# A change to a kernel

A Trainium2 kernel in raw Bass. Each change is traced through the code before it is run; then its result is given, and at the end why.

## The inputs

The reference program's inputs, by name, type and shape:

~~~text
L0_attn_x: float32 [2, 512, 512]
L0_attn_wq: float32 [512, 4096]
L0_attn_wk: float32 [512, 1024]
L0_attn_wv: float32 [512, 1024]
L0_attn_wo: float32 [4096, 512]
L0_ffn_gate_w: int32 [512, 1792]
L0_ffn_gate_z: int32 [4, 1792]
L0_ffn_gate_s: float32 [4, 1792]
L0_ffn_up_w: int32 [512, 1792]
L0_ffn_up_z: int32 [4, 1792]
L0_ffn_up_s: float32 [4, 1792]
L0_ffn_down_w: int32 [1792, 512]
L0_ffn_down_z: int32 [14, 512]
L0_ffn_down_s: float32 [14, 512]
~~~

## The kernel

This version passes the check below. Parts that the changes do not touch are left out, as marked.

~~~python
from contextlib import ExitStack
import numpy as np
import concourse.bass as bass
from concourse import mybir
F32 = mybir.dt.float32
F32R = mybir.dt.float32r
I32 = mybir.dt.int32
ALU = mybir.AluOpType
ACT = mybir.ActivationFunctionType
P = 128
BATCH, SEQ, HID = 2, 512, 512
TOK = BATCH * SEQ
KT = HID // P
TT = TOK // P
QB = SEQ // P
NKV, GQ = 8, 4
INTER = 1792
NI = INTER // P
PAIRS = NI // 2
EPS = 1e-5
MASKED = -3.0e38
def wait(eng, sem, count):
    if isinstance(count, int) and count <= 0:
        return
    eng.wait_ge(sem, count)
# ... lines 26 to 29 left out
class Shared:
# ... lines 31 to 33 left out
    def __init__(self, nc, ctx):
        sb = lambda name, shape, dt=F32: ctx.enter_context(nc.sbuf_tensor(name, shape, dt))
        sem = lambda name: ctx.enter_context(nc.semaphore(name))
        self.ident = sb("ident_sb", [P, P])
        self.xt_hi = sb("xt_hi", [P, KT, TOK], F32R)
        self.xt_lo = sb("xt_lo", [P, KT, TOK], F32R)
        self.y = sb("y", [P, TT, HID])
# ... lines 41 to 45 left out
        self.ps = ctx.enter_context(nc.psum_tensor("ps", [P, 8, 512], F32))
# ... lines 47 to 50 left out
        self.w_split = sem("ffn_w_split")
# ... lines 52 to 60 left out
    def gate_up(self, pe, e, kind, ks=range(KT)):
        ii, hf = ORDER[e]
        s, cols = FfnWeights.slot_of(kind, ii), slice(hf * 512, (hf + 1) * 512)
        for k in ks:
            last = three_passes(pe, self.ps[:, 2 * (e % 2) + kind, :], (self.w_hi[:, s, k, :], self.w_lo[:, s, k, :]),
                                (self.xt_hi[:, k, cols], self.xt_lo[:, k, cols]), k == 0, k == KT - 1)
        if ks[-1] == KT - 1:
            last.then_inc(self.gu_ready, 1)
    def silu(self, act, n, e):
        act.wait_ge(self.gu_ready, n * 8 + (2 * e + 1))
        wait(act, self.mid_done, n * 4 + (e - 1))
        act.activation(self.tables[:, e % 2, :], self.ps[:, 2 * (e % 2) + GATE, :], ACT.Silu).then_inc(self.silu_done, 1)
    def middle(self, dve, n, e):
        dve.wait_ge(self.gu_ready, n * 8 + (2 * e + 2))
        dve.wait_ge(self.silu_done, n * 4 + (e + 1))
        dve.tensor_tensor(self.kept[:, e % 2, :], self.tables[:, e % 2, :], self.ps[:, 2 * (e % 2) + UP, :],
                          ALU.mult).then_inc(self.mid_done, 1)
GATE, UP, DOWN = 0, 1, 2
ORDER = [(0, 0), (0, 1), (1, 0), (1, 1)]
FIRST = [(GATE, 0), (UP, 0)]
IN_BODY = [(GATE, 1, 0), (UP, 1, 0), (DOWN, 0, 0), (GATE, 0, 1), (UP, 0, 1), (DOWN, 1, 0)]
BESIDE = [(0,), (1,), (2, 3), (4, 5)]
EARLY = 3
# ... lines 84 to 90 stand in the diff
    @staticmethod
    def slot_of(kind, ii):
        return 4 + ii if kind == DOWN else 2 * ii + kind
    @staticmethod
    def index(n, at):
        return n * 6 + (2 + at)
    @staticmethod
    def piece(at):
        return FIRST[at + 2] if at < 0 else IN_BODY[at][:2]
    @staticmethod
    def ring_slot(at):
        return (2 + at) % Shared.RING
    def load(self, eng, n, at, kind, ii, pair):
        sh, s = self.sh, self.ring_slot(at)
        wait(eng, sh.w_split, self.index(n, at) - sh.RING + 1)
        self.fetch(eng, s, kind, 2 * pair + ii)
    def fetch(self, eng, s, kind, blk):
        sh = self.sh
        gate_w, gate_z, gate_s, up_w, up_z, up_s, down_w, down_z, down_s = self.weights
        to_w, to_z, to_s = sh.raw(s)
        cols = slice(blk * P, (blk + 1) * P)
        if kind == DOWN:
            spread = lambda t: t[blk:blk + 1, :].rearrange("a c -> (a c)").partition_broadcast(P)
            eng.dma_start(to_w, down_w[cols, :]).then_inc(sh.raw_in[s], 16)
            eng.dma_start(to_z, spread(down_z)).then_inc(sh.raw_in[s], 16)
            eng.dma_start(to_s, spread(down_s)).then_inc(sh.raw_in[s], 16)
        else:
            w, z, sc = (gate_w, gate_z, gate_s) if kind == GATE else (up_w, up_z, up_s)
            cut = lambda t: t.rearrange("p (k c) -> p k c", k=KT)
            eng.dma_start(cut(to_w), w[:, cols].rearrange("(k p) c -> p k c", p=P)).then_inc(sh.raw_in[s], 16)
            eng.dma_start(cut(to_z), z[:, cols].partition_broadcast(P)).then_inc(sh.raw_in[s], 16)
            eng.dma_start(cut(to_s), sc[:, cols].partition_broadcast(P)).then_inc(sh.raw_in[s], 16)
    def dequantise(self, dve, n, at):
        sh, s, q = self.sh, self.ring_slot(at), at % Shared.DQ
        k = self.index(n, at)
        w, z, sc = sh.raw(s)
        dve.wait_ge(sh.raw_in[s], (n * 2 + ((2 + at) // sh.RING + 1)) * 48)
        wait(dve, sh.w_split, k - sh.DQ + 1)
# ... lines 129 to 131 left out
    def load_next(self, eng, k, kind, blk):
        sh, s = self.sh, k % Shared.RING
        wait(eng, sh.scaled, k - sh.RING + 1)
        self.fetch(eng, s, kind, SEVEN_FROM * 2 + blk)
    def down_target(self, n, ii):
        s = ii if n >= SEVEN_FROM and n % 2 == 0 else 4 + ii
# ... lines 138 to 141 left out
    def hi(self, act, n, at, kind, ii):
        act.wait_ge(self.sh.scaled, self.index(n, at) + 1)
        act.activation(self.target(kind, ii)[0], self.sh.dq(at % Shared.DQ), ACT.Copy).then_inc(self.sh.w_hi_done, 1)
    def lo(self, pool, n, at, kind, ii):
        hi, lo = self.target(kind, ii)
        pool.wait_ge(self.sh.w_hi_done, self.index(n, at) + 1)
        pool.tensor_tensor(lo, self.sh.dq(at % Shared.DQ), hi.bitcast(F32), ALU.subtract).then_inc(self.sh.w_split, 1)
SEVEN_FROM = 2
BLOCKS = 2 * (PAIRS - SEVEN_FROM)
U1, U2, G2, S1, S2, S3, S4 = range(7)
T1, T2, T3, T4 = range(4)
class Seven:
    A, B, C = (0, 3), 1, 2
    DONE_P1, DONE_P2, DONE_P5, DONE_P6, DONE_P7, DONE_P4, DONE_P3 = range(1, 8)
    ROW_UP, ROW_DOWN = 10, 9
    def __init__(self, nc, sh, fw, sb, sem):
        self.sh, self.fw = sh, fw
        with ExitStack() as over:
            self.tokens = over.enter_context(nc.sbuf_tensor("tokens", [P, 8, 512], F32))
            self.t = over.enter_context(nc.sbuf_tensor("t_parts", [P, 4, 2, 512], F32))
        self.w_hi = sb("seven_hi", [P, 2, 7, 2, P], F32R)
        self.w_lo = sb("seven_lo", [P, 2, 7, 2, P], F32R)
        self.s = sb("s_parts", [P, 4, 2 * P])
        self.t_hi = sb("t_hi", [P, 4, 2, 512], F32R)
        self.t_lo = sb("t_lo", [P, 4, 2, 512], F32R)
# ... lines 167 to 173 stand in the diff
        self.s_made = sem("s_made")
        self.s_hi_done = sem("s_hi_done")
        self.s_split = sem("s_split")
        self.made = sem("made")
        self.copied = sem("copied")
        self.added = sem("added")
        self.seven_silu = sem("seven_silu")
        self.seven_mid = sem("seven_mid")
# ... lines 182 to 190 stand in the diff
    def bank(self, i):
# ... lines 192 to 206 stand in the diff
        dve.tensor_tensor(t[:, T2, :], x[:, 3, :], t[:, T1, :], ALU.subtract).then_inc(self.t_made, 1)
        dve.wait_ge(self.t_made, 4 * kt + 3)
        dve.tensor_tensor(t[:, T4, :], x[:, 2, :], t[:, T2, :], ALU.subtract).then_inc(self.t_made, 1)
    def t_hi_parts(self, act, kt):
        act.wait_ge(self.t_made, 4 * kt + 4)
        for i in range(4):
            act.activation(self.t_hi[:, i, kt, :], self.t[:, i, kt, :], ACT.Copy).then_inc(self.t_hi_done, 1)
    def t_lo_parts(self, pool, kt):
        for i in range(4):
            pool.wait_ge(self.t_hi_done, 4 * kt + i + 1)
            pool.tensor_tensor(self.t_lo[:, i, kt, :], self.t[:, i, kt, :],
                               self.t_hi[:, i, kt, :].bitcast(F32), ALU.subtract).then_inc(self.t_split, 1)
    def dequantise(self, dve, blk, kind):
        sh, k = self.sh, self.index_of(blk, kind)
# ... lines 221 to 231 stand in the diff
    def part(self, w, blk, first, last):
# ... lines 233 to 238 stand in the diff
    def hi_gate(self, act, blk):
        act.wait_ge(self.sh.scaled, self.index_of(blk, GATE) + 1)
        act.activation(self.part(self.w_hi, blk, G2, G2), self.row(GATE)[:, 256:512], ACT.Copy).then_inc(self.sh.w_hi_done, 1)
    def hi_s(self, act, blk, i):
        act.wait_ge(self.s_made, 4 * blk + 3 + i)
        act.activation(self.part(self.w_hi, blk, S1 + 2 * i, S2 + 2 * i),
                       self.s[:, 2 * i:2 * i + 2, :].rearrange("p m c -> p (m c)"), ACT.Copy).then_inc(self.s_hi_done, 1)
    def hi_down(self, act, blk):
        act.wait_ge(self.sh.scaled, self.index_of(blk, DOWN) + 1)
        n, ii = SEVEN_FROM + blk // 2, blk % 2
        act.activation(self.fw.down_target(n, ii)[0], self.row(DOWN), ACT.Copy).then_inc(self.sh.w_hi_done, 1)
    def split(self, pool, blk, first, last, value, done):
        pool.tensor_tensor(self.part(self.w_lo, blk, first, last), value,
                           self.part(self.w_hi, blk, first, last).bitcast(F32), ALU.subtract).then_inc(done, 1)
# ... lines 253 to 265 stand in the diff
        pool.tensor_tensor(s[:, 1, :], s[:, 0, :], up[:, upper], ALU.subtract).then_inc(self.s_made, 1)
        pool.wait_ge(self.s_made, 4 * blk + 3)
        pool.tensor_tensor(s[:, 3, :], up[:, lower], s[:, 1, :], ALU.subtract).then_inc(self.s_made, 1)
        pool.wait_ge(sh.w_hi_done, self.index_of(blk, GATE) + 1)
        self.split(pool, blk, G2, G2, gate[:, lower], self.s_split)
        for i, done in enumerate((self.s_split, sh.w_split)):
            pool.wait_ge(self.s_hi_done, 2 * blk + i + 1)
            self.split(pool, blk, S1 + 2 * i, S2 + 2 * i, s[:, 2 * i:2 * i + 2, :].rearrange("p m c -> p (m c)"), done)
    def lo_down(self, pool, blk):
        k = self.index_of(blk, DOWN)
        hi, lo = self.fw.down_target(SEVEN_FROM + blk // 2, blk % 2)
        pool.wait_ge(self.sh.w_hi_done, k + 1)
        pool.tensor_tensor(lo, self.row(DOWN), hi.bitcast(F32), ALU.subtract).then_inc(self.sh.w_split, 1)
    def product(self, pe, blk, which, bank, first, token_parts):
        for kt in range(2):
            hi, lo = token_parts(kt)
            last = three_passes(pe, self.bank(bank), [w[:, blk % 2, which, kt, :] for w in (self.w_hi, self.w_lo)],
                                (hi, lo), first and kt == 0, kt == 1, grown=not first)
        last.then_inc(self.made, 1)
    def b_of(self, row, col):
        cols = slice(col * 512, (col + 1) * 512)
        return lambda kt: (self.sh.xt_hi[:, 2 * row + kt, cols], self.sh.xt_lo[:, 2 * row + kt, cols])
    def t_of(self, i):
        return lambda kt: (self.t_hi[:, i, kt, :], self.t_lo[:, i, kt, :])
    def products(self, pe, blk, downs):
        sh, a = self.sh, self.A[blk % 2]
        pe.wait_ge(sh.w_split, self.index_of(blk, UP) + 1)
        if blk >= 2:
            pe.wait_ge(self.seven_silu, 2 * blk - 2)
        elif blk == 0:
            pe.wait_ge(sh.silu_done, (SEVEN_FROM - 1) * 4 + 3)
        else:
            pe.wait_ge(sh.mid_done, (SEVEN_FROM - 1) * 4 + 4)
        self.product(pe, blk, U1, a, True, self.b_of(0, 0))
        if blk:
            pe.wait_ge(self.seven_mid, 2 * blk - 1)
        else:
            pe.wait_ge(sh.mid_done, (SEVEN_FROM - 1) * 4 + 3)
        self.product(pe, blk, U2, self.B, True, self.b_of(1, 0))
        if blk:
            pe.wait_ge(self.seven_mid, 2 * blk)
        else:
            pe.wait_ge(sh.silu_done, (SEVEN_FROM - 1) * 4 + 4)
            pe.wait_ge(self.t_split, 8)
        pe.wait_ge(self.s_split, 2 * blk + 2)
# ... lines 311 to 325 stand in the diff
        act.activation(self.copies[:, i, :], self.bank(self.A[blk % 2]), ACT.Copy).then_inc(self.copied, 1)
    def add_up1(self, dve, blk):
        dve.wait_ge(self.made, 7 * blk + self.DONE_P2)
        dve.wait_ge(self.copied, 3 * blk + 1)
        dve.tensor_tensor(self.bank(self.B), self.bank(self.B), self.copies[:, 0, :], ALU.add).then_inc(self.added, 1)
    def add_gate2(self, dve, blk):
        dve.wait_ge(self.copied, 3 * blk + 3)
        wait(dve, self.seven_silu, 2 * blk - 1)
        dve.tensor_tensor(self.gate2[:, :], self.bank(self.C), self.copies[:, 2, :], ALU.add).then_inc(self.added, 1)
    def add_up2(self, dve, blk):
        dve.wait_ge(self.made, 7 * blk + self.DONE_P3)
        dve.tensor_tensor(self.bank(self.C), self.bank(self.C), self.copies[:, 1, :], ALU.add).then_inc(self.added, 1)
    def silu_gate2(self, act, blk):
        act.wait_ge(self.added, 3 * blk + 2)
        wait(act, self.seven_mid, 2 * blk)
        act.activation(self.sh.tables[:, 1, :], self.gate2[:, :], ACT.Silu).then_inc(self.seven_silu, 1)
    def silu_gate1(self, act, blk):
        act.wait_ge(self.made, 7 * blk + self.DONE_P4)
        wait(act, self.seven_mid, 2 * blk - 1)
        act.activation(self.sh.tables[:, 0, :], self.bank(self.A[blk % 2]), ACT.Silu).then_inc(self.seven_silu, 1)
    def middle(self, dve, blk, hf, mid_split):
        n, ii = SEVEN_FROM + blk // 2, blk % 2
# ... lines 348 to 350 left out
        dve.tensor_tensor(self.sh.kept[:, hf, :], self.sh.tables[:, hf, :], self.bank(self.C if hf else self.B),
                          ALU.mult).then_inc(self.seven_mid, 1)
def ffn_block(nc, sh, fw, x, out):
    gu_ready = sh.gu_ready
    with ExitStack() as ctx:
        sb = lambda name, shape, dt=F32: ctx.enter_context(nc.sbuf_tensor(name, shape, dt))
        sem = lambda name: ctx.enter_context(nc.semaphore(name))
# ... lines 358 to 360 left out
        acc = sb("ffn_acc", [P, TT, HID])
        sv = Seven(nc, sh, fw, sb, sem)
        res = sv.tokens
        ps = sh.ps
        ps_down = ps[:, 4:8, :]
# ... lines 366 to 369 left out
        mid_split = sem("mid_split")
        down_ready = sem("down_ready")
        acc_done = sem("acc_done")
        res_in = sem("res_in")
        gate_done = sem("gate_done")
        gated = sem("gated")
        last_gated = sem("last_gated")
        last_joined = sem("last_joined")
        joined = sem("joined")
        stored = sem("stored")
        block = ctx.enter_context(nc.Block())
# ... lines 381 to 390 stand in the diff
                for e in range(4):
                    for at, kind, ii, ahead in pieces(n, e):
# ... lines 393 to 399 stand in the diff
                fw.load_next(sp, sv.index_of(blk, DOWN), DOWN, blk)
            sp.wait_ge(sv.made, 7 * BLOCKS)
            sp.dma_start(res[:, :, :], x.rearrange("(t p) h -> p t h", p=P)).then_inc(res_in, 16)
            for t in range(TT):
                if t == TT - 1:
                    break
                sp.wait_ge(joined, t + 1)
                sp.dma_start(out[t * P:(t + 1) * P, :], res[:, t, :]).then_inc(stored, 16)
            for i, half in enumerate(HALVES):
                sp.wait_ge(last_joined, i + 1)
                sp.dma_start(out[(TT - 1) * P:TT * P, half], res[:, TT - 1, half]).then_inc(stored, 16)
            sp.wait_ge(stored, 16 * (TT + 1))
        @block.tensor
        def _(pe):
            def gate_up(n, e):
                ii = ORDER[e][0]
                for kind in (GATE, UP):
                    wait(pe, sh.w_split, (fw.index(n, kind) if ii else fw.index(n, kind - 3)) + 1)
                    if kind == GATE:
                        wait(pe, silu_done, n * 4 + (e - 1))
                    else:
                        wait(pe, mid_done, n * 4 + (e - 1))
                    sh.gate_up(pe, e, kind)
            def down(after, t, last=False, cols=slice(0, HID), bank=None):
                bank = t if bank is None else bank
# ... lines 425 to 431 stand in the diff
                                        [w[:, cols] for w in fw.down_target(after - 1, ii)], ii == 0, ii == 1)
                done.then_inc(down_ready, 1)
            for n in range(SEVEN_FROM):
                for e in range(EARLY_PRODUCTS if n == 0 else 0, 4):
                    gate_up(n, e)
                    if n and e < 2:
                        for t in range(4 * e, 4 * e + 4):
                            down(n, t)
            for blk in range(BLOCKS):
                def downs(which):
                    for t in which:
                        down(SEVEN_FROM + blk // 2, 4 * (blk % 2) + t)
                sv.products(pe, blk, downs)
            for t in range(TT - 1):
                down(PAIRS, t, True)
            for i, half in enumerate(HALVES):
                down(PAIRS, TT - 1, True, half, TT - 1 + i)
        @block.scalar
        def _(act):
            def hi_of_mid(n, ii, hf):
                if n < SEVEN_FROM:
                    act.wait_ge(mid_done, n * 4 + (2 * ii + hf + 1))
                else:
                    act.wait_ge(sv.seven_mid, 2 * (2 * (n - SEVEN_FROM) + ii) + hf + 1)
                before = (n - 1) * TT if (ii, hf) == (0, 1) else (n - 1) * TT + (TT // 2 if hf == 0 else TT)
                wait(act, down_ready, before)
                act.activation(mid_hi[:, place(n, ii, hf), :], mid[:, hf, :], ACT.Copy).then_inc(mid_hi_done, 1)
            for n in range(SEVEN_FROM):
                for e in range(4):
                    split = pieces(n, e)
                    for at, kind, ii, _ahead in split[:1]:
                        fw.hi(act, n, at, kind, ii)
                    if n or e >= EARLY_MIDDLES:
                        sh.silu(act, n, e)
                    for at, kind, ii, _ahead in split[1:]:
                        fw.hi(act, n, at, kind, ii)
                    if n == SEVEN_FROM - 1:
                        for blk, kind in seven_beside(e):
                            if kind == UP:
                                sv.hi_up(act, blk)
                            elif kind == GATE:
                                sv.hi_gate(act, blk)
                                sv.hi_s(act, blk, 0)
                                sv.hi_s(act, blk, 1)
# ... lines 476 to 484 stand in the diff
                if blk:
                    hi_of_mid(n, ii, 0)
                if blk < BLOCKS:
                    sv.copy(act, blk, 0)
                if blk:
                    hi_of_mid(n, ii, 1)
                if blk == BLOCKS:
                    break
                if more:
                    sv.hi_up(act, blk + 1)
                sv.copy(act, blk, 1)
                if more:
                    sv.hi_gate(act, blk + 1)
                    sv.hi_s(act, blk + 1, 0)
                sv.copy(act, blk, 2)
                if more:
                    sv.hi_s(act, blk + 1, 1)
                sv.hi_down(act, blk)
# ... lines 503 to 513 stand in the diff
        def _(pool):
            def split_mid(n, ii, hf):
                pool.wait_ge(mid_hi_done, n * 4 + (2 * ii + hf + 1))
# ... lines 517 to 528 stand in the diff
                                sv.lo_up_and_gate(pool, blk)
# ... lines 530 to 538 stand in the diff
                if blk:
                    split_mid(n, ii, 0)
                    split_mid(n, ii, 1)
                if blk + 1 < BLOCKS:
                    sv.lo_up_and_gate(pool, blk + 1)
                if blk < BLOCKS:
                    sv.lo_down(pool, blk)
            for t in range(TT - 1):
                if t == 0:
                    pool.wait_ge(res_in, 16)
                pool.wait_ge(gated, t + 1)
                pool.tensor_tensor(res[:, t, :], acc[:, t, :], res[:, t, :], ALU.add).then_inc(joined, 1)
        @block.vector
# ... lines 552 to 558 stand in the diff
            dve.wait_ge(sh.y_ready, NKV * TT)
            dve.tensor_tensor(sh.y[:, TT - 1, :], ps[:, 7, :], sh.y[:, TT - 1, :], ALU.add)
            for n in range(SEVEN_FROM):
# ... lines 562 to 567 stand in the diff
                    if n or e >= EARLY_MIDDLES:
                        wait(dve, mid_split, n * 4 + (e - 1))
                        sh.middle(dve, n, e)
# ... lines 571 to 580 stand in the diff
                    sv.middle(dve, blk - 1, 0, mid_split)
# ... lines 582 to 587 stand in the diff
                sv.add_up1(dve, blk)
                if more:
                    sv.dequantise(dve, blk + 1, GATE)
                accumulate(n, 4 * ii)
# ... lines 592 to 599 stand in the diff
                    gate(t - 1)
            t = TT - 1
            for i, half in enumerate(HALVES):
                dve.wait_ge(down_ready, PAIRS * TT + i)
                dve.tensor_tensor(acc[:, t, half], ps_down[:, (t + i) % 4, half], acc[:, t, half], ALU.add).then_inc(acc_done, 1)
                if i == 0:
                    gate(t - 1)
            dve.wait_ge(res_in, 16)
            for i, half in enumerate(HALVES):
                dve.wait_ge(gate_done, t + i + 1)
                dve.tensor_tensor(gate_of(t + i)[:, half], gate_of(t + i)[:, half], sh.y[:, t, half], ALU.mult).then_inc(last_gated, 1)
            for i, half in enumerate(HALVES):
                dve.wait_ge(last_gated, i + 1)
                dve.tensor_tensor(res[:, t, half], gate_of(t + i)[:, half], res[:, t, half], ALU.add).then_inc(last_joined, 1)
def attention_block(nc, sh, fw, x, wq, wk, wv, wo, cos_in, sin_in, causal_in, keep_in, ident_in):
    K_, Q_, V_, WO_ = 0, 1, 5, 6
# ... lines 616 to 618 left out
    ident, xt_hi, xt_lo, y, w_hi, w_lo = sh.ident, sh.xt_hi, sh.xt_lo, sh.y, sh.w_hi, sh.w_lo
# ... lines 620 to 627 left out
    with ExitStack() as ctx:
        sb = lambda name, shape, dt=F32: ctx.enter_context(nc.sbuf_tensor(name, shape, dt))
        sem = lambda name: ctx.enter_context(nc.semaphore(name))
# ... lines 631 to 653 left out
        stats = sb("stats", [P, TT, 6])
        mv = sb("mv", [P, TT, 2])
        var, root, r0, r2, corr, rstd = (sb(name, [P, TT]) for name in ("var", "root", "r0", "r2", "corr", "rstd"))
# ... lines 657 to 664 left out
        x_in = [sem(f"x_in{t}") for t in range(TT)]
# ... lines 666 to 680 left out
        w_split = sem("w_split")
# ... lines 682 to 706 left out
        def over_heads(eng, body):
            body(0, False)
            with eng.Fori(1, NKV - 1) as g:
# ... lines 710 to 715 left out
        def load_weight(eng, g, p):
            s = p % RING
            wait(eng, w_split, g * NPIECE + (p - RING + 1))
# ... lines 719 to 725 left out
            eng.dma_start(dst, src).then_inc(raw_in[s], 16)
# ... lines 727 to 736 left out
        def weight_lo(pool, g, p):
            pool.wait_ge(w_hi_done, g * NPIECE + (p + 1))
            hi, lo = split_target(g, p)
            pool.tensor_tensor(lo, raw[p % RING][:, :], hi.bitcast(F32), ALU.subtract).then_inc(w_split, 1)
# ... lines 741 to 748 left out
        def after(g, b, j):
# ... lines 750 to 754 left out
        BANK = ((0, 1, 2, 0, 1, 2, 0), (1, 2, 0, 1, 2, 0, 1))
        FREE = ((-1, 0, -2), (-2, -1, 0))
        bank = lambda b, k: ps_proj[:, BANK[b][k], :]
        GROUP = TT // 2
        @block.sync
        def _(sp):
            def load_x(tiles):
                for t in tiles:
                    sp.dma_start(xin[:, t, :], x[t * P:(t + 1) * P, :]).then_inc(x_in[t], 16)
            load_x(range(0, GROUP, 2))
            for p in range(2):
                load_weight(sp, 0, p)
            load_x(range(GROUP, TT, 2))
            sp.dma_start(cos[:, :], cos_in).then_inc(table_in, 16)
            sp.dma_start(sin[:, :], sin_in).then_inc(table_in, 16)
            sp.dma_start(causal[:, :], causal_in).then_inc(table_in, 16)
            sp.dma_start(keep[:, :, :], keep_in).then_inc(table_in, 16)
            for p in range(2, NPIECE):
                load_weight(sp, 0, p)
            def body(g, last):
                if not last:
                    for p in range(NPIECE):
                        load_weight(sp, g + 1, p)
            over_heads(sp, body)
            sp.wait_ge(w_split, NKV * NPIECE)
            for at in range(-2, 0):
                fw.load(sp, 0, at, *FIRST[at + 2], 0)
            for at, (kind, ii, pair) in enumerate(IN_BODY[:EARLY_LOADS]):
                fw.load(sp, 0, at, kind, ii, pair)
        @block.tensor
        def _(pe):
            def project(g, unit, b, k):
                wait(pe, w_split, g * NPIECE + (k + 1))
                wait(pe, proj_drained, unit * PROJ + (k - 2 if k >= 3 else FREE[b][k]))
                for t in range(KT):
                    cols = slice(b * SEQ, (b + 1) * SEQ)
                    last = three_passes(pe, bank(b, k), (w_hi[:, k, t, :], w_lo[:, k, t, :]),
                                        (xt_hi[:, t, cols], xt_lo[:, t, cols]), t == 0, t == KT - 1)
                last.then_inc(proj_ready, 1)
            def turn_v(unit, b):
# ... lines 795 to 798 left out
                for t in range(QB):
                    last = pe.transpose(bank(b, TURN)[:, t * P:(t + 1) * P], v_t[:, t * P:(t + 1) * P], ident[:, :])
                last.then_inc(proj_ready, 1)
            def scores(n, unit, b, j, heads=range(GQ)):
                wait(pe, exp_done, n * GQ)
                w0 = windows(j)[0]
                for h in heads:
                    wait(pe, rope_split, unit * 5 + (h + 2))
# ... lines 807 to 816 left out
            def weigh_values(n, unit, b, j):
                pe.wait_ge(proj_drained, unit * PROJ + PROJ)
                wait(pe, o_split, n)
# ... lines 820 to 824 left out
            def project_out(g, b, j):
# ... lines 826 to 829 left out
                else:
                    owner = g
                    wait(pe, w_split, g * NPIECE + NPIECE)
                n = g * 8 + (4 * b + j)
                pe.wait_ge(o_split, n)
                wait(pe, y_added, n - 1)
# ... lines 836 to 846 left out
            def ffn_product(e, kind, ks=range(KT)):
                if ks[0] == 0:
                    pe.wait_ge(sh.w_split, fw.index(0, kind if ORDER[e][0] else kind - 2) + 1)
                    if e == 0:
                        pe.wait_ge(proj_drained, UNITS * PROJ - (1 if kind == GATE else 0))
                    if (e, kind) == (1, UP):
                        pe.wait_ge(kept_done, UNITS * (2 * QB - 1))
                sh.gate_up(pe, e, kind, ks)
            def project_first():
                cols, out = slice(0, SEQ), bank(0, K_)
# ... lines 857 to 859 left out
                for t in range(KT):
                    pe.matmul(out, w_hi[:, K_, t, :], xt_hi[:, t, cols], start=t == 0, stop=False)
                pe.wait_ge(w_split, 1)
                for t in range(KT):
                    pe.matmul(out, w_lo[:, K_, t, :], xt_hi[:, t, cols], start=False, stop=False)
                pe.wait_ge(xt_done, GROUP)
                for t in range(KT):
                    last = pe.matmul(out, w_hi[:, K_, t, :], xt_lo[:, t, cols], start=False, stop=t == KT - 1)
                last.then_inc(proj_ready, 1)
            pe.wait_ge(idle_in, 1)
            for _i in range(IDLE_PRODUCTS):
                pe.matmul(ps[:, TT - 1, :], idle[:, 0:P], idle, start=True, stop=True)
# ... lines 872 to 881 left out
            pe.wait_ge(xt_done, TT)
            project(0, 1, 1, 0)
            project(0, 1, 1, 1)
            def body(g, last):
                for b in range(2):
                    unit = g * 2 + b
                    ahead = not (last and b == 1)
                    gn, un, bn = (g, g * 2 + 1, 1) if b == 0 else (g + 1, g * 2 + 2, 0)
                    for j in range(QB):
                        n = g * 8 + (4 * b + j)
                        turn_probs(n)
                        if ahead and j == QB - 1:
# ... lines 894 to 896 left out
                        elif ahead:
                            scores(n + 1, un, bn, 0)
                        if ahead and j < QB - 1:
# ... lines 900 to 902 left out
                        elif not ahead and j < QB - 2:
                            ffn_product(0, UP, range(2) if j == 0 else range(2, KT))
                        elif not ahead:
                            ffn_product(1, GATE, range(2) if j < QB - 1 else range(2, KT))
                        project_out(g, b, j)
                        if last and b == 0 and j == QB - 1:
                            ffn_product(0, GATE)
                        if not ahead and j == QB - 1:
                            ffn_product(1, UP, range(2))
                        weigh_values(n, unit, b, j)
                        if not ahead and j == QB - 1:
                            ffn_product(1, UP, range(2, KT))
                        if ahead and j < QB - 1 and after(g, b, j):
                            project(gn, un, bn, after(g, b, j))
# ... lines 917 to 919 left out
        def _(act):
# ... lines 921 to 928 left out
            def hi_of_v(unit, b):
                act.wait_ge(proj_ready, unit * PROJ + PROJ)
                act.activation(v_hi[:, b, :, :], bank(b, TURN).rearrange("p (t c) -> p t c", t=QB),
# ... lines 932 to 948 left out
            def root_of_var(group):
                cols = slice(group * GROUP, (group + 1) * GROUP)
                act.wait_ge(var_done, TT // 2 * (group + 1) + group + 1)
                act.activation(root[:, cols], var[:, cols], ACT.Sqrt).then_inc(root_done, 1)
            def hi_of_x(group):
                for t in range(group * GROUP, (group + 1) * GROUP):
                    act.wait_ge(turned, t + 1)
                    act.activation(xt_hi[:, :, t * P:(t + 1) * P],
                                   ps[:, t, :].rearrange("p (k c) -> p k c", k=KT), ACT.Copy).then_inc(xt_hi_done, 1)
            for t in range(1, TT, 2):
# ... lines 959 to 985 left out
            act.activation(v_t[:, :], bank(0, V_), ACT.Copy).then_inc(v_drained, 1)
# ... lines 987 to 993 left out
            def body(g, last):
                for b in range(2):
                    ahead = not (last and b == 1)
                    unit = g * 2 + b
                    un, bn = (g * 2 + 1, 1) if b == 0 else (g * 2 + 2, 0)
                    for j in range(QB):
                        n = g * 8 + (4 * b + j)
                        more = ahead or j < QB - 1
# ... lines 1002 to 1005 left out
                        if more:
                            exps(n + 1)
                        if ahead and j < QB - 1 and left(g, b, j):
                            hi_of_roped(un, bn, left(g, b, j))
                        if ahead and j == QB - 1:
                            hi_of_v(un, bn)
                        if more:
                            normalise(n + 1)
                        if ahead and j < 2:
# ... lines 1015 to 1017 left out
                        if last:
                            for at in FFN_AT.get((b, j), ()):
                                fw.hi(act, 0, at, *fw.piece(at))
                        hi_of_o(n, j)
                        if last and (b, j) == FFN_BEHIND:
                            fw.hi(act, 0, -2, *fw.piece(-2))
                        if not last:
                            for p in SPLIT_AT[b, j]:
                                if p < WO_:
                                    act.wait_ge(proj_ready, (g * 2 + 1) * PROJ + (p + 1))
                                else:
                                    wait(act, y_ready, g * 8)
# ... lines 1030 to 1035 left out
        def _(pool):
# ... lines 1037 to 1045 left out
            def sum_of_roped(i):
                pool.wait_ge(sin_done, 2 * i + 2)
                pool.wait_ge(proj_drained, i + 1)
                pool.tensor_tensor(roped_first[i % 4], roped_first[i % 4], direct[:, i % 2, :], ALU.add).then_inc(rope_sum, 1)
# ... lines 1050 to 1058 left out
            pool.wait_ge(turned, TT)
            pool.memset(y[:, TT - 1, :], 0.0).then_inc(y_zeroed, 1)
            for p in range(WO_, WO_ + 2):
                weight_lo(pool, 0, p)
            def body(g, last):
                for b in range(2):
                    ahead = not (last and b == 1)
                    unit = g * 2 + b
                    un, bn = (g * 2 + 1, 1) if b == 0 else (g * 2 + 2, 0)
                    for j in range(QB):
# ... lines 1069 to 1073 left out
                        if ahead and j < QB - 1 and left(g, b, j):
                            lo_of_roped(un, bn, left(g, b, j))
                        if ahead and j < 2:
# ... lines 1077 to 1079 left out
                        if last:
                            for at in FFN_AT.get((b, j), ()):
                                fw.lo(pool, 0, at, *fw.piece(at))
                        if last and (b, j) == FFN_BEHIND:
                            fw.lo(pool, 0, -2, *fw.piece(-2))
# ... lines 1085 to 1089 left out
        def _(dve):
# ... lines 1091 to 1097 left out
            def variance(group):
                c = slice(group * GROUP, (group + 1) * GROUP)
                dve.wait_ge(var_done, GROUP * (group + 1) + group)
                dve.tensor_scalar(var[:, c], mv[:, c, 1], EPS, None, ALU.add).then_inc(var_done, 1)
            def normed(group):
                c = slice(group * GROUP, (group + 1) * GROUP)
                done = 5 * group
                dve.wait_ge(root_done, group + 1)
                dve.reciprocal(r0[:, c], root[:, c]).then_inc(newton, 1)
                dve.wait_ge(newton, done + 1)
                dve.tensor_tensor(r2[:, c], r0[:, c], r0[:, c], ALU.mult).then_inc(newton, 1)
                dve.wait_ge(newton, done + 2)
                dve.tensor_tensor(corr[:, c], r2[:, c], var[:, c], ALU.mult).then_inc(newton, 1)
                dve.wait_ge(newton, done + 3)
                a, k = (-0.5, 1.5) if group == 0 else (0.5, -1.5)
                dve.tensor_scalar(r2[:, c], corr[:, c], a, k, ALU.mult, ALU.add).then_inc(newton, 1)
                dve.wait_ge(newton, done + 4)
# ... lines 1115 to 1117 left out
                dve.wait_ge(newton, done + 5)
# ... lines 1119 to 1121 left out
            def lo_of_x(group):
                for t in range(group * GROUP, (group + 1) * GROUP):
                    dve.wait_ge(xt_hi_done, t + 1)
                    dve.tensor_tensor(xt_lo[:, :, t * P:(t + 1) * P], ps[:, t, :].rearrange("p (k c) -> p k c", k=KT),
                                      xt_hi[:, :, t * P:(t + 1) * P].bitcast(F32), ALU.subtract).then_inc(xt_done, 1)
            def drain_v(unit, b):
                dve.wait_ge(proj_ready, unit * PROJ + (V_ + 1))
                dve.tensor_copy(v_t[:, :], bank(b, V_)).then_inc(proj_drained, 1)
            def lo_of_v(unit, b):
                dve.wait_ge(v_hi_done, unit + 1)
                dve.tensor_tensor(v_lo[:, b, :, :], bank(b, TURN).rearrange("p (t c) -> p t c", t=QB),
                                  v_hi[:, b, :, :].bitcast(F32),
                                  ALU.subtract).then_inc(proj_drained, 2 if isinstance(unit, int) and unit == 0 else 1)
            def rope_first(i):
                half, at = P // 2, bank(0, i)
                dve.wait_ge(proj_ready, i + 1)
                wait(dve, rope_split, i - 3)
                dve.tensor_tensor(roped_first[i % 4][0:half, :], at[half:P, :], sin[half:P, :], ALU.mult).then_inc(sin_done, 1)
                dve.tensor_tensor(roped_first[i % 4][half:P, :], at[0:half, :], sin[0:half, :], ALU.mult).then_inc(sin_done, 1)
                wait(dve, rope_sum, i - 1)
                dve.tensor_tensor(direct[:, i % 2, :], at, cos[:, :], ALU.mult).then_inc(proj_drained, 1)
            def rope(unit, b, i):
                half, at, to = P // 2, bank(b, i), row_of(unit, b, i)
                rows = 4 if isinstance(unit, int) and unit == 0 else 2
                dve.wait_ge(proj_ready, unit * PROJ + (i + 1))
                wait(dve, rope_split, unit * 5 + (i + 1 - rows))
# ... lines 1148 to 1152 left out
                dve.tensor_tensor(to, at, to, ALU.add).then_inc(proj_drained, 1)
            def fold_and_max(n, j):
# ... lines 1155 to 1160 left out
                else:
                    dve.tensor_tensor(own, own, over_h(causal[:, :]), ALU.add).then_inc(folded, 1)
# ... lines 1163 to 1177 left out
            def add_y(g, b, j):
                if isinstance(g, int) and (g, b, j) == (0, 0, 0):
                    return
                tile = (4 * b + j - 1) % TT
# ... lines 1182 to 1184 left out
                if isinstance(g, int) and g == 0 and tile < TT - 1:
                    dve.tensor_copy(y[:, tile, :], ps_y).then_inc(y_added, 1)
                else:
                    dve.tensor_tensor(y[:, tile, :], ps_y, y[:, tile, :], ALU.add).then_inc(y_added, 1)
# ... lines 1189 to 1193 left out
            statistics(range(GROUP, TT))
# ... lines 1195 to 1207 left out
            def body(g, last):
                for b in range(2):
                    ahead = not (last and b == 1)
                    unit = g * 2 + b
                    un, bn = (g * 2 + 1, 1) if b == 0 else (g * 2 + 2, 0)
                    for j in range(QB):
                        n = g * 8 + (4 * b + j)
                        more = ahead or j < QB - 1
                        unfold(n, unit, j)
                        if more:
                            fold_and_max(n + 1, (j + 1) % QB)
                        if ahead and j < QB - 1 and left(g, b, j):
                            rope(un, bn, left(g, b, j))
                        if ahead and j == QB - 1:
                            lo_of_v(un, bn)
                        if more:
                            invert(n + 1)
                        if ahead and j < 2:
                            rope(un, bn, before(g, b, j))
                        if ahead and j == 2:
# ... lines 1228 to 1230 left out
                        if last:
                            for at in FFN_AT.get((b, j), ()):
                                dve.wait_ge(rope_split, UNITS * 5)
                                fw.dequantise(dve, 0, at)
                        add_y(g, b, j)
                        lo_of_o(n, j)
                        if last and (b, j) == FFN_BEHIND:
                            dve.wait_ge(rope_split, UNITS * 5 - 1)
                            fw.dequantise(dve, 0, -2)
# ... lines 1240 to 1243 left out
def build(nc, a, out):
    with ExitStack() as ctx:
        sh = Shared(nc, ctx)
        x = a["L0_attn_x"].rearrange("b s h -> (b s) h")
        fw = FfnWeights(sh, [a[f"L0_ffn_{m}_{v}"] for m in ("gate", "up", "down") for v in "wzs"])
        attention_block(nc, sh, fw, x, a["L0_attn_wq"], a["L0_attn_wk"], a["L0_attn_wv"], a["L0_attn_wo"],
                        a["rope_cos"], a["rope_sin"], a["causal"], a["keep"], a["ident"])
        ffn_block(nc, sh, fw, x, out.rearrange("b s h -> (b s) h"))
# ... lines 1252 to 1278 left out
~~~

## The check

Each version is built for the chip and then run in the instruction-level simulator with its race detector on. The run must end, and the outputs must be finite and agree with the reference within bounds. A version can fail by a data race, a semaphore race, a deadlock, NaN or inf, wrong values, a read of memory that it has not written, or a refusal by the build. The simulator fills memory that was never written with NaN and refuses most reads of bytes that still belong to an earlier tile. The race detector takes semaphore waits and drains, with what follows from them, as order. Queue order serves between TensorE's matmuls and transposes, except in the row-tile case below; on another engine it does not order a compute instruction's write after an earlier compute instruction's read, whatever the distance. It also counts as data races, when nothing orders them, two engines on one PSUM bank and 32-partition quadrant, reads included; two matmuls from different row tiles of one tiling mode into one bank and quadrant; and two Pool instructions in which different Q7 cores both read or both write the same 16 partitions, the cores being counted from each operand's start partition. A wait on an engine's compute instruction covers its earlier compute instructions. Most reads of SBUF or PSUM bytes last written under another tensor's name are refused, padding included.

## Change 1, to the kernel above

~~~diff
--- before.py
+++ after.py
@@ -84,7 +84,6 @@
 EARLY_LOADS = 5
 EARLY_PRODUCTS = 2
 EARLY_MIDDLES = 2
-ZEROED = 4
 class FfnWeights:
     def __init__(self, sh, weights):
         self.sh, self.weights = sh, weights
@@ -167,7 +166,7 @@
         self.gate_row = sb("gate_row", [P, 512])
         self.copies = sb("copies", [P, 3, 512])
         self.gate2 = sb("gate2", [P, 512])
-        self.x_made = sem("x_made")
+        self.x_made = [sem(f"x_made{kt}") for kt in range(2)]
         self.t_made = sem("t_made")
         self.t_hi_done = sem("t_hi_done")
         self.t_split = sem("t_split")
@@ -182,9 +181,13 @@
     @staticmethod
     def index_of(blk, kind):
         n, ii = SEVEN_FROM + blk // 2, blk % 2
+        if kind == DOWN and blk < 0:
+            return FfnWeights.index(n, 4 + ii)
         if kind == DOWN:
             return FfnWeights.index(n, (2 if ii == 0 else (3 if n == PAIRS - 1 else 5)))
         ahead = 0 if kind == UP else 1
+        if blk == 0:
+            return FfnWeights.index(n - 1, 2 + ahead)
         return FfnWeights.index(n, ahead) if ii else FfnWeights.index(n - 1, 3 + ahead)
     def row(self, kind):
         return self.gate_row[:, :] if kind == GATE else self.sh.work[:, self.ROW_UP if kind == UP else self.ROW_DOWN, :]
@@ -192,15 +195,15 @@
         return self.sh.ps[:, i, :]
     def x_of(self, kt):
         return self.tokens[:, 4 * kt:4 * kt + 4, :]
-    def x_parts(self, pool, kt):
-        sh, x = self.sh, self.x_of(kt)
+    def x_parts(self, eng, kt):
+        sh, x, done = self.sh, self.x_of(kt), self.x_made[kt]
         for i, (k, hf) in enumerate(((kt, 0), (kt, 1), (2 + kt, 0), (2 + kt, 1))):
             cols = slice(hf * 512, (hf + 1) * 512)
-            pool.tensor_tensor(x[:, i, :], sh.xt_hi[:, k, cols].bitcast(F32), sh.xt_lo[:, k, cols].bitcast(F32),
-                               ALU.add).then_inc(self.x_made, 1)
+            eng.tensor_tensor(x[:, i, :], sh.xt_hi[:, k, cols].bitcast(F32), sh.xt_lo[:, k, cols].bitcast(F32),
+                              ALU.add).then_inc(done, 1)
     def t_parts(self, dve, kt):
         x, t = self.x_of(kt), self.t[:, :, kt, :]
-        dve.wait_ge(self.x_made, 4 * kt + 4)
+        dve.wait_ge(self.x_made[kt], 4)
         dve.tensor_tensor(t[:, T1, :], x[:, 1, :], x[:, 0, :], ALU.subtract).then_inc(self.t_made, 1)
         dve.tensor_tensor(t[:, T3, :], x[:, 3, :], x[:, 1, :], ALU.subtract).then_inc(self.t_made, 1)
         dve.wait_ge(self.t_made, 4 * kt + 1)
@@ -221,11 +224,11 @@
         w, z, sc = sh.raw(k % sh.RING)
         dve.wait_ge(sh.raw_in[k % sh.RING], (k // sh.RING + 1) * 48)
         if kind == DOWN:
-            dve.wait_ge(sh.w_split, self.index_of(blk - 1, DOWN) + 1 if blk > -1 else FfnWeights.index(1, 2) + 1)
+            dve.wait_ge(sh.w_split, (self.index_of(blk - 1, DOWN) if blk > -2 else FfnWeights.index(SEVEN_FROM - 1, 0)) + 1)
         elif blk > 0:
             dve.wait_ge(self.s_split, 2 * blk - 1)
         else:
-            dve.wait_ge(sh.w_split, FfnWeights.index(1, 1) + 1)
+            dve.wait_ge(sh.w_split, FfnWeights.index(SEVEN_FROM - 1, 1) + 1)
         dve.tensor_tensor(self.row(kind), w, z, ALU.subtract).then_inc(sh.zero_off, 1)
         dve.wait_ge(sh.zero_off, k + 1)
         dve.tensor_tensor(self.row(kind), self.row(kind), sc, ALU.mult).then_inc(sh.scaled, 1)
@@ -233,6 +236,8 @@
         return w[:, blk % 2, first:last + 1, :, :].rearrange("p m k c -> p (m k c)")
     def hi_up(self, act, blk):
         act.wait_ge(self.sh.scaled, self.index_of(blk, UP) + 1)
+        if blk == 0:
+            act.wait_ge(self.t_split, 8)
         if blk >= 2:
             act.wait_ge(self.made, 7 * (blk - 1))
         act.activation(self.part(self.w_hi, blk, U1, U2), self.row(UP), ACT.Copy).then_inc(self.sh.w_hi_done, 1)
@@ -253,13 +258,13 @@
     def lo_up_and_gate(self, pool, blk):
         sh, up, gate, s = self.sh, self.row(UP), self.row(GATE), self.s
         upper, lower = slice(0, 256), slice(256, 512)
+        if blk == 0:
+            pool.wait_ge(self.t_split, 8)
         pool.wait_ge(sh.w_hi_done, self.index_of(blk, UP) + 1)
         self.split(pool, blk, U1, U2, up, sh.w_split)
         pool.wait_ge(sh.scaled, self.index_of(blk, GATE) + 1)
         if blk:
             pool.wait_ge(sh.w_split, self.index_of(blk, UP))
-        else:
-            pool.wait_ge(self.t_split, 8)
         pool.tensor_tensor(s[:, 0, :], gate[:, upper], gate[:, lower], ALU.add).then_inc(self.s_made, 1)
         pool.tensor_tensor(s[:, 2, :], up[:, upper], gate[:, upper], ALU.subtract).then_inc(self.s_made, 1)
         pool.wait_ge(self.s_made, 4 * blk + 1)
@@ -311,15 +316,17 @@
         self.product(pe, blk, S1, self.C, True, self.t_of(T1))
         pe.wait_ge(self.copied, 3 * blk + 1)
         self.product(pe, blk, S2, a, False, self.t_of(T2))
-        downs(range(0, 2))
+        second, third, behind = (((0,), (1,), (2, 3)) if blk == BLOCKS - 1 else ((0, 1), (2, 3), ()))
+        downs(second)
         pe.wait_ge(sh.w_split, self.index_of(blk, GATE) + 1)
         pe.wait_ge(self.copied, 3 * blk + 2)
         self.product(pe, blk, S3, a, False, self.t_of(T3))
-        downs(range(2, 4))
+        downs(third)
         pe.wait_ge(self.copied, 3 * blk + 3)
         self.product(pe, blk, G2, a, False, self.t_of(T4))
         pe.wait_ge(self.added, 3 * blk + 2)
         self.product(pe, blk, S4, self.C, False, self.b_of(1, 1))
+        downs(behind)
     def copy(self, act, blk, i):
         act.wait_ge(self.made, 7 * blk + (self.DONE_P1, self.DONE_P6, self.DONE_P7)[i])
         wait(act, self.added, 3 * blk - (2, 0, 1)[i])
@@ -381,10 +388,11 @@
         def place(n, ii, hf):
             return (0, 3 + n % 2)[hf] if ii == 0 else 1 + hf
         def pieces(n, e):
-            return [(at, *IN_BODY[at]) for at in BESIDE[e] if not (n == 0 and at < EARLY)
-                    and not (n == SEVEN_FROM - 1 and at >= 3)]
+            if n == 0:
+                return [(at, *IN_BODY[at]) for at in ((), (), (3, 4), (5,))[e]]
+            return [(at, *IN_BODY[at]) for at in BESIDE[e] if n < SEVEN_FROM - 1 or at < 2]
         def seven_beside(e):
-            return {2: ((0, UP),), 3: ((0, GATE), (-1, DOWN))}.get(e, ())
+            return {2: ((0, UP), (0, GATE)), 3: ((-2, DOWN), (-1, DOWN))}.get(e, ())
         @block.sync
         def _(sp):
             for n in range(SEVEN_FROM):
@@ -393,7 +401,9 @@
                         if n == 0 and at < EARLY_LOADS:
                             continue
                         fw.load(sp, n, at, kind, ii, n + ahead)
-            for blk in range(-1, BLOCKS):
+            for blk, kind in ((0, UP), (0, GATE), (-2, DOWN), (-1, DOWN)):
+                fw.load_next(sp, sv.index_of(blk, kind), kind, blk)
+            for blk in range(BLOCKS):
                 if blk + 1 < BLOCKS:
                     fw.load_next(sp, sv.index_of(blk + 1, UP), UP, blk + 1)
                     fw.load_next(sp, sv.index_of(blk + 1, GATE), GATE, blk + 1)
@@ -425,7 +435,7 @@
                 hf, at = t // 4, slice(t % 4 * P, (t % 4 + 1) * P)
                 pe.wait_ge(mid_split, after * 4 + (-1 if hf == 0 else 0))
                 pe.wait_ge(sh.w_split, fw.index(after, -3 if last else -1) + 1)
-                pe.wait_ge(acc_done, after * TT + (ZEROED - TT + bank - 4 + 1))
+                wait(pe, acc_done, after * TT + (bank - TT - 4 + 1))
                 for ii in range(2):
                     q = place(after - 1, ii, hf)
                     done = three_passes(pe, ps_down[:, bank % 4, cols], (mid_hi[:, q, at], mid_lo[:, q, at]),
@@ -476,9 +486,8 @@
                             else:
                                 sv.hi_down(act, blk)
                     hi_of_mid(n, *ORDER[e])
-                    if n == 0 and e == 3:
+                    if n == 1 and e == 0:
                         sv.t_hi_parts(act, 0)
-                    if n == 1 and e == 0:
                         sv.t_hi_parts(act, 1)
             for blk in range(BLOCKS + 1):
                 more, n, ii = blk + 1 < BLOCKS, SEVEN_FROM + (blk - 1) // 2, (blk - 1) % 2
@@ -503,11 +512,11 @@
                 sv.silu_gate2(act, blk)
                 sv.silu_gate1(act, blk)
             for t in range(TT - 1):
-                act.wait_ge(acc_done, ZEROED + TT * (PAIRS - 1) + t + 1)
+                act.wait_ge(acc_done, TT * (PAIRS - 1) + t + 1)
                 wait(act, gated, t - 3)
                 act.activation(gate_of(t), acc[:, t, :], ACT.Silu).then_inc(gate_done, 1)
             for i, half in enumerate(HALVES):
-                act.wait_ge(acc_done, ZEROED + TT * PAIRS + i)
+                act.wait_ge(acc_done, TT * PAIRS + i)
                 wait(act, gated, TT - 4 + i)
                 act.activation(gate_of(TT - 1 + i)[:, half], acc[:, TT - 1, half], ACT.Silu).then_inc(gate_done, 1)
         @block.gpsimd
@@ -517,12 +526,12 @@
                 q = place(n, ii, hf)
                 pool.tensor_tensor(mid_lo[:, q, :], mid[:, hf, :], mid_hi[:, q, :].bitcast(F32),
                                    ALU.subtract).then_inc(mid_split, 1)
-            for t in range(0, TT, TT // ZEROED):
-                pool.memset(acc[:, t:t + TT // ZEROED, :], 0.0).then_inc(acc_done, 1)
             for n in range(SEVEN_FROM):
                 for e in range(4):
                     for at, kind, ii, _ahead in pieces(n, e):
                         fw.lo(pool, n, at, kind, ii)
+                        if (n, at) == (0, 4):
+                            sv.x_parts(pool, 1)
                     if n == SEVEN_FROM - 1:
                         for blk, kind in seven_beside(e):
                             if kind == GATE:
@@ -530,9 +539,7 @@
                             elif kind == DOWN:
                                 sv.lo_down(pool, blk)
                     split_mid(n, *ORDER[e])
-                    if (n, e) in ((0, 1), (0, 2)):
-                        sv.x_parts(pool, e - 1)
-                    if (n, e) in ((1, 0), (1, 1)):
+                    if n == 1 and e < 2:
                         sv.t_lo_parts(pool, e)
             for blk in range(BLOCKS + 1):
                 n, ii = SEVEN_FROM + (blk - 1) // 2, (blk - 1) % 2
@@ -552,7 +559,10 @@
         def _(dve):
             def accumulate(after, t):
                 dve.wait_ge(down_ready, after * TT + (t + 1 - TT))
-                dve.tensor_tensor(acc[:, t, :], ps_down[:, t % 4, :], acc[:, t, :], ALU.add).then_inc(acc_done, 1)
+                if after == 1:
+                    dve.tensor_copy(acc[:, t, :], ps_down[:, t % 4, :]).then_inc(acc_done, 1)
+                else:
+                    dve.tensor_tensor(acc[:, t, :], ps_down[:, t % 4, :], acc[:, t, :], ALU.add).then_inc(acc_done, 1)
             def gate(t):
                 dve.wait_ge(gate_done, t + 1)
                 dve.tensor_tensor(acc[:, t, :], gate_of(t), sh.y[:, t, :], ALU.mult).then_inc(gated, 1)
@@ -562,6 +572,8 @@
                 for e in range(4):
                     for at, _kind, _ii, _ahead in pieces(n, e):
                         fw.dequantise(dve, n, at)
+                        if (n, at) == (0, 4):
+                            sv.x_parts(dve, 0)
                     if n == SEVEN_FROM - 1:
                         for blk, kind in seven_beside(e):
                             sv.dequantise(dve, blk, kind)
@@ -571,10 +583,9 @@
                     if n and e < 2:
                         for t in range(4 * e, 4 * e + 4):
                             accumulate(n, t)
-                    if n == 0 and e >= 2:
-                        sv.t_parts(dve, e - 2)
-                if n == 0:
-                    dve.wait_ge(acc_done, ZEROED)
+                    if (n, e) == (0, 3):
+                        sv.t_parts(dve, 0)
+                        sv.t_parts(dve, 1)
             for blk in range(BLOCKS + 1):
                 more, n, ii = blk + 1 < BLOCKS, SEVEN_FROM + blk // 2, blk % 2
                 if blk:
@@ -582,6 +593,8 @@
                     sv.add_up2(dve, blk - 1)
                     sv.middle(dve, blk - 1, 1, mid_split)
                 if blk == BLOCKS:
+                    accumulate(PAIRS - 1, TT - 2)
+                    accumulate(PAIRS - 1, TT - 1)
                     break
                 if more:
                     sv.dequantise(dve, blk + 1, UP)
@@ -592,8 +605,9 @@
                 accumulate(n, 4 * ii + 1)
                 sv.dequantise(dve, blk, DOWN)
                 sv.add_gate2(dve, blk)
-                accumulate(n, 4 * ii + 2)
-                accumulate(n, 4 * ii + 3)
+                if more:
+                    accumulate(n, 4 * ii + 2)
+                    accumulate(n, 4 * ii + 3)
             for t in range(TT - 1):
                 accumulate(PAIRS, t)
                 if t >= 1:
~~~

### Trace

1. Hunks in the diff's order.
- `ZEROED` is removed. `x_made` becomes two semaphores.
- `index_of` places block 0's UP/GATE at `n-1, 2/3` and the negative DOWNs at 4 and 5.
- `x_parts` takes an engine, and `t_parts` waits on `x_made[kt]`.
- Seven's `dequantise` changes its `w_split` counts for `work` rows 9 and 10.
- `hi_up` and `lo_up_and_gate` gain an early `t_split` wait.
- PE's `downs` are regrouped for the last block.
- `pieces`, `seven_beside` and the SP load order change.
- `down`'s `acc_done` counts drop the zeroing. ACT's `t_hi_parts` and `acc_done` counts change.
- Pool loses the memset, and the x parts are shared between Pool and DVE.
- DVE copies on first accumulation, and the last two block tiles are accumulated later.

2. Are the indices still a gap-free sequence? `index` is n*6+2+at. Pair 0 ends at 7, and n=1 keeps at 0 and 1, giving 8 and 9. Block 0 UP is index(1,2)=10 and GATE is 11. DOWN -2 has n=1, ii=0, so 12; DOWN -1 is 13. Block 1 gives UP 14 and GATE 15, DOWN 0 is 16, block 2 gives 17 and 18, DOWN 1 is 19. The last DOWN (blk 9) is index(6,3)=41. SP issues 8, 9, then 10, 11, 12, 13, then 14, 15, 16. DVE, ACT and Pool visit (0,UP),(0,GATE) at e=2 and the two DOWNs at e=3, the same order. The sequence holds.

3. Is the right weight fetched? `load_next` uses `SEVEN_FROM * 2 + blk`: -2 gives block 2, -1 gives 3, which are pair 1's down blocks. `down_target(1, ii)` gives slots 4 and 5, and `down(2, t)` reads the same target after w_split >= index(2,-1)+1 = 14. Correct.

4. Raw ring: the count `n*2` per six pieces implies three slots. k=10 waits scaled >= 8, the piece 7 that last used slot 1; k=12 waits 10, piece 9. `raw_in` for k=10 waits 4*48. The middle case k=16 waits scaled 14. Matching.

5. Row reuse. UP (10) writes row 10, last used by at=1 (index 9); the wait is index(1,1)+1 = 10. DOWN -2 writes row 9, last used by index 8; its wait is index(1,0)+1 = 9. DOWN -1 waits index_of(-2)+1 = 13, DOWN 0 waits 14. The mapping of `dq` is left out, but the old constants (UP after at 1, DOWN after at 2) agree with row 10 odd, row 9 even. The lo split comes after the hi copy, so `w_split` covers both readers.

6. Can e=2 or e=3 of n=1 deadlock? ACT's e=2 now starts with silu(1,2), which needs gu_ready 13 and mid_done 5. PE's gate_up(1,2) needs w_split 9 and 10, both from Pool at e=0,1. ACT then waits t_split 8; Pool supplies it after split_mid(1,1), which needs only ACT's e=1. At e=3 DVE waits w_split 13; Pool's lo_down(-2) needs w_hi_done 13, ACT's hi_down(-2) after silu(1,3). That silu needs gu_ready 15 and mid_done 6, both earlier. There is no cycle.

7. Are down slots 4 and 5 overwritten while down(1,t) reads them? hi_down(-2) waits scaled 13. DVE issues that piece after accumulate(1,7), which waits down_ready 8. All eight downs are finished, so this is ordered.

8. Aliased storage. `tokens` is 16384 bytes and `t_parts` 16384. `seven_hi` 14336, `seven_lo` 14336 and `s_parts` 4096 total 32768, the same range if allocation reuses it in order. hi_up(0) could overwrite tokens that DVE reads in `t_parts`. `act.wait_ge(self.t_split, 8)` closes it: t_split 8 follows t_hi_done 8, which follows t_made 8. Pool's first split and its s writes follow its own t_split wait. `t_hi` and `t_lo` lie beyond.

9. x parts. DVE writes tokens 0:4 after piece (0,4), incrementing `x_made[0]` to 4; Pool writes 4:8 with `x_made[1]`. Each semaphore has one producer. t_parts(0) waits for DVE's own four; the Trainium skill's VectorE page says the DRAIN does not make a same-engine read-after-write safe. t_parts(1) waits for Pool, whose x parts follow lo(0,4), dependent on ACT's hi(0,4) after silu(0,2) with gu_ready 5. DVE gets there after middle(0,3), which needs mid_split 2 only. No cycle. The t_made waits 1, 3, 5, 7 follow DVE order. DVE's first writes to `tokens` follow its y_ready >= NKV*TT wait, so the attention products are finished.

10. n=0 pieces (3,4) at e=2: hi writes slots 0 and 1, read by early products e=0,1. ACT's preceding hi_of_mid waits mid_done 2, hence gu_ready 4, so both products are done. dequantise(0,4) waits by DQ, inferred as 2, for w_split 5, supplied earlier. Piece 5 waits 6, supplied by Pool at e=2. Fine.

11. Does removing the memset leave acc unwritten? At n=1, e=0 and 1 copy tiles 0..7 with `after == 1`, all of acc before any add. The copy from PSUM into SBUF is legal on DVE. Removed wait: PE down(1,0..3) has no acc_done wait now. Bank 7 is read by DVE's y add at the start; PE waits mid_done 3 before the UP product of gate_up(1,0), and middle(0,2) follows that read on DVE. Ordered.

12. acc_done counts. down(1,4) waits 1: copy of tile 0, same bank 4. down(6,6) waits 48+6-11 = 43, tile (6,2). down(7,0) waits 45 = (6,4), down(7,2) waits 47 = (6,6). The last half product, bank index 8, waits 53 = (7,4), which is bank 4. ACT's first gate waits 49, the halves 56 and 57. accumulate(2,t) reads acc tile t after down(2,t), which waited for at least t+5 increments. These agree.

13. Last block, blk 9: PE does tile 4, S3, tile 5, G2, S4, then 6 and 7. DVE accumulates 4 and 5 before add_gate2; neither needs S4. PE's S4 needs added 29, from add_gate2, which needs copied 30. Tiles 6 and 7 wait acc_done 43 and 44, from blk 8. At blk 10 DVE runs add_up2 (made 70) and the middles, then accumulates 6 and 7. ACT's hi_of_mid(6,1,1) waits down_ready 48, from PE's `behind`, blocked by nothing later. No cycle; the mid buffers are still guarded.

14. `products(0)` waits w_split 11, t_split 8, s_split 2 and w_split 12; all are supplied at e=2. For blk 1, w_split 15 comes from Pool's loop at blk 0. SP's residual load waits made 70, while the late downs read other tensors.

15. No fault is found. The riskiest new access is hi_up(0) over the aliased tokens; the t_split wait of 8 closes it. Remaining risk lies in unprinted lines: `dq`, the block boundary and a possible hidden use of a removed name. The forecast is that the check passes.

Verdict before the run: it passes the check (chance of passing: 88 in 100).

### Result

The version passed the check. It also gave the right result on a Trainium2 chip.

## Why change 1 passed

A near version deadlocked:

~~~text
DeadlockException: Deadlock detected!
simulate(): machine quiescent with 22 timeline(s) still parked — deadlock:
  core 0 I-4265: parked on SemWait { wait: SyncWait { sync_type: semaphore, id: 106, ant_name: Some("ffn_w_split"), wait_mode: sem_ge_imm, wait_value: Some(7), wait_reg: None }, receive_overhead_ns: 0 }
  core 0 I-4490: parked on SemWait { wait: SyncWait { sync_type: semaphore, id: 106, ant_name: Some("ffn_w_split"), wait_mode: sem_ge_imm, wait_value: Some(7), wait_reg: None }, receive_overhead_ns: 12 }
[cut]
~~~

From that version to this one:

~~~diff
--- before.py
+++ after.py
@@ -389,6 +389,7 @@
             return (0, 3 + n % 2)[hf] if ii == 0 else 1 + hf
         def pieces(n, e):
-            return [(at, *IN_BODY[at]) for at in BESIDE[e] if not (n == 0 and at < EARLY)
-                    and not (n == SEVEN_FROM - 1 and at >= 2)]
+            if n == 0:
+                return [(at, *IN_BODY[at]) for at in ((), (), (3, 4), (5,))[e]]
+            return [(at, *IN_BODY[at]) for at in BESIDE[e] if n < SEVEN_FROM - 1 or at < 2]
         def seven_beside(e):
             return {2: ((0, UP), (0, GATE)), 3: ((-2, DOWN), (-1, DOWN))}.get(e, ())
@@ -473,6 +474,4 @@
                     if n or e >= EARLY_MIDDLES:
                         sh.silu(act, n, e)
-                    if n == 0 and e == 3:
-                        sv.t_hi_parts(act, 0)
                     for at, kind, ii, _ahead in split[1:]:
                         fw.hi(act, n, at, kind, ii)
@@ -489,4 +488,5 @@
                     hi_of_mid(n, *ORDER[e])
                     if n == 1 and e == 0:
+                        sv.t_hi_parts(act, 0)
                         sv.t_hi_parts(act, 1)
             for blk in range(BLOCKS + 1):
@@ -540,6 +540,6 @@
                                 sv.lo_down(pool, blk)
                     split_mid(n, *ORDER[e])
-                    if (n, e) in ((0, 3), (1, 1)):
-                        sv.t_lo_parts(pool, n)
+                    if n == 1 and e < 2:
+                        sv.t_lo_parts(pool, e)
             for blk in range(BLOCKS + 1):
                 n, ii = SEVEN_FROM + (blk - 1) // 2, (blk - 1) % 2
@@ -584,6 +584,7 @@
                         for t in range(4 * e, 4 * e + 4):
                             accumulate(n, t)
-                    if (n, e) in ((0, 2), (1, 0)):
-                        sv.t_parts(dve, n)
+                    if (n, e) == (0, 3):
+                        sv.t_parts(dve, 0)
+                        sv.t_parts(dve, 1)
             for blk in range(BLOCKS + 1):
                 more, n, ii = blk + 1 < BLOCKS, SEVEN_FROM + blk // 2, blk % 2
~~~

The fragile place is DVE's own queue at pair 0. `sv.x_parts(dve, 0)` is issued behind piece (0, 4), and `t_parts(dve, 0)` opens with `dve.wait_ge(self.x_made[kt], 4)`, met only by those four instructions. The code decides the case: a wait must stand behind its own engine's increments in program order.

Here `((), (), (3, 4), (5,))[e]` puts piece 4 at e = 2, and `(n, e) == (0, 3)` puts both t parts an iteration later, so the order holds.

The near version used `BESIDE`, with piece 3 at e = 2 and pieces 4 and 5 at e = 3, but ran `t_parts(dve, 0)` at the end of (0, 2). Its diff leaves the `x_parts` trigger alone. DVE therefore waited for x parts it would issue only at e = 3. Piece 4 has index 6 and was never dequantised, so `w_split` stopped at 6.

The message shows two waits for `ffn_w_split` at 7. Likely they are SP's load of index 9 (9 - 3 + 1 = 7) and PE's UP wait in `gate_up(1, 0)` (index(1, -2) + 1 = 7). The cut message does not name the engines or show DVE's wait. Either the earlier piece or the later t parts alone would restore this order (not run).

The trace in hindsight. The forecast was right. Steps 9 and 10 together decide it: x parts behind piece (0, 4) at e = 2, t parts behind middle(0, 3). They did not single this order out as the risk; step 15 named the aliased tokens.

Step 14 is false: "all are supplied at e=2". `t_split` 8 comes from `t_lo_parts(pool, 1)` at (1, 1).

Step 9 is false: "needs mid_split 2 only". middle(0, 3) also waits `gu_ready` 8 and `silu_done` 4.

Step 1 is false where it says that the `w_split` counts change for rows 9 and 10. Only DOWN's count for row 9 changes; for UP and GATE, `index(SEVEN_FROM - 1, 1) + 1` is still `index(1, 1) + 1` = 10.

The DQ depth and dq row mapping (steps 5, 10), the ring size (step 4) and the early middles behind mid_done 2 (step 10) rest on left-out lines. The pass settles the doubt about removed names and the block boundary for the simulator; the chip run gave the right result.

To carry over. When work is hung on a piece index and its consumer on a loop index, recompute at which iteration that piece is issued, and check that an engine waiting for its own increments meets the producer first in its queue.
